# A change to a kernel

A Trainium2 kernel in Tile for eight cores. Each change is traced through the code before it is run; then its result is given, and at the end why.

## The inputs

From the reference program:

~~~python
kernel_name = 'mk_xattn_ffn_d1_seqx_r2_e051df'
~~~

The reference program's inputs, by name, type and shape, before any split over the cores:

~~~text
x: bfloat16 [8, 512, 512]
ctx_1024: bfloat16 [8, 512, 512]
L0_xattn_Wq: bfloat16 [512, 512]
L0_xattn_bq: bfloat16 [512]
L0_xattn_Wk: bfloat16 [512, 512]
L0_xattn_bk: bfloat16 [512]
L0_xattn_Wv: bfloat16 [512, 512]
L0_xattn_bv: bfloat16 [512]
L0_xattn_Wo: bfloat16 [512, 512]
L0_xattn_bo: bfloat16 [512]
L0_ffn_U1: bfloat16 [512, 128]
L0_ffn_V1: bfloat16 [128, 2048]
L0_ffn_b1: bfloat16 [2048]
L0_ffn_U2: bfloat16 [2048, 128]
L0_ffn_V2: bfloat16 [128, 512]
L0_ffn_b2: bfloat16 [512]
~~~

## The kernel

This version passes the check below.

~~~python
import math
import concourse.bass as bass
import concourse.tile as tile
from concourse import mybir
from concourse.libnrt import PhysicalAddress, logical_to_physical_core_id
from concourse.masks import make_identity
from concourse.replica_groups import get_dma_mask_from_physical
BF = mybir.dt.bfloat16
F32 = mybir.dt.float32
ALU = mybir.AluOpType
ACTF = mybir.ActivationFunctionType
POOL = mybir.EngineType.Pool
SP = mybir.EngineType.SP
ENGINES = {
    mybir.EngineType.PE, mybir.EngineType.Activation, mybir.EngineType.DVE, mybir.EngineType.Pool, mybir.EngineType.SP,
}
EPS = 1e-5
MOST = 1e30
def input_shard_spec():
    return {
        "x": (("core_a", "core_b", "hbm"), None, None),
        "ctx_1024": (("core_a", "core_b", "hbm"), None, None),
    }
def _phys(arm, rank):
    return logical_to_physical_core_id(arm.logical - arm.logical % 8 + rank, arm.node_id_4)
def kernel(tc, ins, outs):
    nc = tc.nc
    x, ctx = ins["x"], ins["ctx_1024"]
    Wq, bq = ins["L0_xattn_Wq"], ins["L0_xattn_bq"]
    Wk, bk = ins["L0_xattn_Wk"], ins["L0_xattn_bk"]
    Wv, bv = ins["L0_xattn_Wv"], ins["L0_xattn_bv"]
    Wo, bo = ins["L0_xattn_Wo"], ins["L0_xattn_bo"]
    U1, V1, b1 = ins["L0_ffn_U1"], ins["L0_ffn_V1"], ins["L0_ffn_b1"]
    U2, V2, b2 = ins["L0_ffn_U2"], ins["L0_ffn_V2"], ins["L0_ffn_b2"]
    out = outs[0]
    scale = 1.0 / math.sqrt(32.0)
    with (
        tc.sbuf_pool(name="const", bufs=1) as cp,
        tc.sbuf_pool(name="work", bufs=3) as wp,
        tc.psum_pool(name="ps", bufs=3) as psm,
    ):
        ctxT = cp.tile([128, 4, 512], BF, name="ctxT")
        wkT = cp.tile([128, 4, 512], BF, name="wkT")
        wqT = cp.tile([128, 4, 512], BF, name="wqT")
        wvT = cp.tile([128, 4, 512], BF, name="wvT")
        woT = cp.tile([128, 4, 512], BF, name="woT")
        xs = cp.tile([128, 4, 512], BF, name="xs")
        brow = cp.tile([24, 128], BF, name="brow")
        b1p = cp.tile([128, 128], BF, name="b1p")
        ind = cp.tile([128, 4, 4, 128], BF, name="ind")
        bvb = cp.tile([128, 512], BF, name="bvb")
        bob = cp.tile([128, 512], BF, name="bob")
        b2b = cp.tile([128, 512], BF, name="b2b")
        u1 = cp.tile([128, 4, 128], BF, name="u1")
        v1 = cp.tile([128, 2048], BF, name="v1")
        u2 = cp.tile([128, 16, 128], BF, name="u2")
        v2 = cp.tile([128, 512], BF, name="v2")
        ident = cp.tile([128, 128], BF, name="ident")
        mhalf = cp.tile([128, 4], F32, name="mhalf")
        zero = cp.tile([128, 512], BF, name="zero")
        junk = cp.tile([128, 8], F32, name="junk")
        vext = cp.tile([128, 4, 16, 33], BF, name="vext")
        bcol = cp.tile([128, 24], F32, name="bcol")
        xn = cp.tile([128, 4, 512], BF, name="xn")
        xnT = cp.tile([128, 4, 512], BF, name="xnT")
        mv = cp.tile([128, 4, 2], F32, name="mv")
        rstd = cp.tile([128, 4], F32, name="rstd")
        st = cp.tile([128, 4, 6], F32, name="st")
        KT = cp.tile([128, 4, 512], BF, name="KT")
        PA = cp.tile([128, 4, 3 * 512], BF, name="PA")
        PB = cp.tile([128, 4, 7 * 512], BF, name="PB")
        QT = cp.tile([128, 4, 512], BF, name="QT")
        xb = cp.tile([128, 4, 512], F32, name="xb")
        attnT = cp.tile([128, 4, 512], BF, name="attnT")
        res = cp.tile([128, 4, 512], BF, name="res")
        rl = cp.tile([128, 2, 4, 8, 1], F32, name="rl")
        x1 = cp.tile([128, 4, 512], F32, name="x1")
        x1b = cp.tile([128, 4, 512], F32, name="x1b")
        xn2 = cp.tile([128, 4, 512], BF, name="xn2")
        xn2T = cp.tile([128, 4, 4, 128], BF, name="xn2T")
        mv2 = cp.tile([128, 4, 2], F32, name="mv2")
        st2 = cp.tile([128, 4, 6], F32, name="st2")
        rs2 = cp.tile([128, 4], F32, name="rs2")
        P1 = cp.tile([128, 512], BF, name="P1")
        HT = cp.tile([128, 16, 512], BF, name="HT")
        Q2 = cp.tile([128, 512], BF, name="Q2")
        okm = cp.tile([128, 64], F32, name="okm")
        okb = cp.tile([128, 1], BF, name="okb")
        ones = cp.tile([128, 1], BF, name="ones")
        flag = cp.tile([1, 16], F32, name="flag")
        flags = cp.tile([1, 8, 16], F32, name="flags")
        fsum = cp.tile([1, 1], F32, name="fsum")
        fint = cp.tile([1, 1], mybir.dt.int32, name="fint")
        recv = [cp.tile([128, 7, 512], BF, name=f"recv{i}") for i in range(4)]
        def bcast(v):
            return v.rearrange("(o d) -> o d", o=1).broadcast_to([128, 512])
        def transposed(dst, src, lo, hi, eng=nc.sync):
            eng.dma_start_transpose(out=dst[:, :, lo:hi], in_=src[lo:hi, :])
        sched = tc.manual_schedule(engines=ENGINES)
        sched.__enter__()
        nc.vector.memset(b1p[:], 0.0)
        xr = x[0].rearrange("(a p) d -> p a d", p=128)
        nc.sync.dma_start(out=xs[:, 0:2], in_=xr[:, 0:2])
        nc.vector.memset(junk[:], 0.0)
        nc.vector.memset(zero[:], 0.0)
        nc.scalar.activation(out=junk[:], in_=junk[:], func=ACTF.Exp, scale=1.0)
        transposed(ctxT, ctx[0], 0, 256)
        nc.scalar.dma_start(out=brow[0:4, :], in_=bq.rearrange("(a b) -> a b", b=128))
        nc.scalar.dma_start(out=brow[4:8, :], in_=bk.rearrange("(a b) -> a b", b=128))
        nc.scalar.dma_start(out=brow[8:24, :], in_=b1.rearrange("(a b) -> a b", b=128))
        nc.scalar.dma_start(out=b1p[0:16, :], in_=b1.rearrange("(a b) -> a b", b=128))
        transposed(wkT, Wk, 0, 256)
        transposed(wqT, Wq, 0, 256)
        nc.sync.dma_start(out=xs[:, 2:4], in_=xr[:, 2:4])
        transposed(wkT, Wk, 256, 512)
        transposed(wqT, Wq, 256, 512)
        transposed(ctxT, ctx[0], 256, 512)
        transposed(wvT, Wv, 0, 512)
        nc.sync.dma_start(out=bvb[:], in_=bcast(bv))
        transposed(woT, Wo, 0, 512)
        nc.sync.dma_start(out=bob[:], in_=bcast(bo))
        nc.sync.dma_start(out=u1[:], in_=U1.rearrange("(a p) r -> p a r", p=128))
        nc.sync.dma_start(out=v1[:], in_=V1[:, :])
        nc.sync.dma_start(out=u2[:], in_=U2.rearrange("(a p) r -> p a r", p=128))
        nc.sync.dma_start(out=v2[:], in_=V2[:, :])
        nc.sync.dma_start(out=b2b[:], in_=bcast(b2))
        make_identity(nc, ident[:])
        nc.gpsimd.memset(mhalf[:], -0.5)
        nc.gpsimd.memset(ones[:], 1.0)
        nc.gpsimd.memset(vext[:, :, :, 32:33], 1.0)
        nc.gpsimd.memset(ind[:], 0.0)
        for _ in range(11):
            w = psm.tile([128, 512], F32, name="warm", tag="m")
            nc.tensor.matmul(w[:], lhsT=zero[:, 0:128], rhs=zero[:], start=True, stop=True)
        def bn1(a):
            nc.vector.bn_stats(out=st[:, a, :], in_=xs[:, a, :])
        def ln1(h):
            bn1(2 * h)
            bn1(2 * h + 1)
            rstd1(h)
        def rstd1(h):
            a2 = slice(2 * h, 2 * h + 2)
            for a in (2 * h, 2 * h + 1):
                nc.vector.bn_aggr(out=mv[:, a, :], in_=st[:, a, :])
            nc.vector.tensor_scalar(out=rstd[:, a2], in0=mv[:, a2, 1], scalar1=EPS, scalar2=None, op0=ALU.add)
            nc.gpsimd.tensor_tensor(out=rstd[:, a2], in0=rstd[:, a2], in1=mhalf[:, 0:2], op=ALU.pow)
        def ln1_apply(h):
            for a in (2 * h, 2 * h + 1):
                nc.vector.tensor_scalar(
                    out=xn[:, a, :], in0=xs[:, a, :], scalar1=mv[:, a, 0:1], scalar2=rstd[:, a : a + 1],
                    op0=ALU.subtract, op1=ALU.mult,
                )
        def x_transpose(a):
            pt = psm.tile([128, 4, 128], BF, name="ptx", tag="m")
            for d in range(4):
                nc.tensor.transpose(pt[:, d, :], xn[:, a, d * 128 : (d + 1) * 128], ident[:])
            nc.vector.tensor_copy(out=xnT[:, :, a * 128 : (a + 1) * 128], in_=pt[:])
        def proj(g, h, wT, src, dst, bofs, eng):
            p = psm.tile([128, 256], F32, name="pp", tag="m")
            cols = slice(h * 256, h * 256 + 256)
            for d in range(4):
                nc.tensor.matmul(
                    p[:], lhsT=wT[:, d, g * 128 : (g + 1) * 128], rhs=src[:, d, cols], start=(d == 0), stop=(d == 3)
                )
            bias = bcol[:, bofs + g : bofs + g + 1]
            if eng == "act":
                nc.scalar.activation(out=dst[:, g, cols], in_=p[:], func=ACTF.Identity, bias=bias, scale=1.0)
            else:
                nc.vector.tensor_scalar(out=dst[:, g, cols], in0=p[:], scalar1=bias, scalar2=None, op0=ALU.add)
        def K(g, h, eng="dve"):
            proj(g, h, wkT, ctxT, KT, 4, eng)
        def Q(g, h, eng="dve"):
            proj(g, h, wqT, xnT, QT, 0, eng)
        def V(kb):
            p = psm.tile([128, 16, 32], F32, name="pv", tag="m")
            for d in range(4):
                nc.tensor.matmul(
                    p[:], lhsT=ctxT[:, d, kb * 128 : (kb + 1) * 128], rhs=wvT[:, d, :], start=(d == 0), stop=(d == 3)
                )
            nc.vector.tensor_tensor(
                out=vext[:, kb, :, 0:32], in0=p[:], in1=bvb[:].rearrange("p (h e) -> p h e", e=32), op=ALU.add
            )
        po = [None] * 4
        pool = {"m": psm}
        def O(i, ds):
            q = slice(i * 128, (i + 1) * 128)
            if ds[0] == 0:
                po[i] = pool["o3" if i == 3 else "m"].tile(
                    [128, 512], F32, name="po", tag="q" if i == 3 else "m"
                )
            for d in ds:
                nc.tensor.matmul(po[i][:], lhsT=attnT[:, d, q], rhs=woT[:, d, :], start=(d == 0), stop=(d == 3))
        def res1(i):
            nc.vector.tensor_tensor(out=x1[:, i, :], in0=po[i][:], in1=xb[:, i, :], op=ALU.add)
        def bn2(i):
            nc.vector.bn_stats(out=st2[:, i, :], in_=x1[:, i, :])
        def rstd2(i):
            nc.vector.bn_aggr(out=mv2[:, i, :], in_=st2[:, i, :])
            r = rs2[:, i : i + 1]
            nc.vector.tensor_scalar(out=r, in0=mv2[:, i, 1:2], scalar1=EPS, scalar2=None, op0=ALU.add)
            nc.gpsimd.tensor_tensor(out=r, in0=r, in1=mhalf[:, 0:1], op=ALU.pow)
        def ln2(i):
            bn2(i)
            rstd2(i)
        def norm(i):
            nc.vector.tensor_scalar(
                out=xn2[:, i, :], in0=x1[:, i, :], scalar1=mv2[:, i, 0:1], scalar2=rs2[:, i : i + 1],
                op0=ALU.subtract, op1=ALU.mult,
            )
        def add_b2(i):
            nc.gpsimd.tensor_tensor(out=x1b[:, i, :], in0=x1[:, i, :], in1=b2b[:], op=ALU.add)
        def add_bo(a):
            nc.gpsimd.tensor_tensor(out=xb[:, a, :], in0=xs[:, a, :], in1=bob[:], op=ALU.add)
        def up_t(i):
            tp = psm.tile([128, 4, 128], BF, name="tpx", tag="m")
            for d in range(4):
                nc.tensor.transpose(tp[:, d, :], xn2[:, i, d * 128 : (d + 1) * 128], ident[:])
            nc.vector.tensor_copy(out=xn2T[:, i], in_=tp[:])
        def up(i):
            pu = psm.tile([128, 128], F32, name="pu", tag="m")
            for d in range(4):
                nc.tensor.matmul(pu[:], lhsT=u1[:, d, :], rhs=xn2T[:, i, d, :], start=(d == 0), stop=(d == 3))
            nc.vector.tensor_copy(out=P1[:, i * 128 : (i + 1) * 128], in_=pu[:])
        def hidden(i, cs, fold=True):
            c = slice(i * 128, (i + 1) * 128)
            for f4 in cs:
                ph = pool["h"].tile([128, 4, 128], F32, name="ph", tag="h")
                if fold:
                    nc.tensor.matmul(ph[:], lhsT=b1p[:], rhs=ind[:, f4], start=True, stop=False)
                for f in range(4):
                    ft = f4 * 4 + f
                    nc.tensor.matmul(
                        ph[:, f, :], lhsT=v1[:, ft * 128 : (ft + 1) * 128], rhs=P1[:, c],
                        start=not fold, stop=(f == 3 or not fold),
                    )
                if fold:
                    nc.scalar.activation(
                        out=HT[:, f4 * 4 : f4 * 4 + 4, c], in_=ph[:], func=ACTF.Gelu_apprx_tanh, scale=1.0
                    )
                else:
                    for f in range(4):
                        ft = f4 * 4 + f
                        nc.scalar.activation(
                            out=HT[:, ft, c], in_=ph[:, f, :], func=ACTF.Gelu_apprx_tanh,
                            bias=bcol[:, 8 + ft : 9 + ft], scale=1.0,
                        )
        def down(i):
            c = slice(i * 128, (i + 1) * 128)
            pq = psm.tile([128, 128], F32, name="pq", tag="m")
            for ft in range(16):
                nc.tensor.matmul(pq[:], lhsT=u2[:, ft, :], rhs=HT[:, ft, c], start=(ft == 0), stop=(ft == 15))
            nc.vector.tensor_copy(out=Q2[:, c], in_=pq[:])
        def fin(i):
            py = psm.tile([128, 512], F32, name="py", tag="m")
            nc.tensor.matmul(py[:], lhsT=Q2[:, i * 128 : (i + 1) * 128], rhs=v2[:], start=True, stop=True)
            nc.vector.tensor_tensor(out=res[:, i, :], in0=py[:], in1=x1b[:, i, :], op=ALU.add)
        def health_a():
            r = rl[:].rearrange("p a g c e -> p (a g c e)")
            nc.vector.tensor_scalar(out=okm[:], in0=r, scalar1=1.0 / MOST, scalar2=None, op0=ALU.is_ge)
            nc.vector.scalar_tensor_tensor(
                out=okm[:], in0=r, scalar=MOST, in1=okm[:], op0=ALU.is_le, op1=ALU.mult
            )
            with nc.allow_low_precision("counts up to 64 are exact in bf16"):
                nc.vector.reduce_sum(out=okb[:], in_=okm[:], axis=mybir.AxisListType.X)
        def health_b():
            p = psm.tile([1, 1], F32, name="pk", tag="m")
            nc.tensor.matmul(p[:], lhsT=okb[:], rhs=ones[:], start=True, stop=True)
            nc.vector.tensor_scalar(
                out=flag[:], in0=p[:].broadcast_to([1, 16]), scalar1=-1.0, scalar2=8192.0, op0=ALU.mult, op1=ALU.add
            )
        rounds = {
            0: [[(0, 0), (0, 1), (1, 1)], [(1, 0), (2, 0)], [(2, 1), (3, 1), (3, 0)]],
            1: [
                [(0, 2), (0, 0)], [(0, 3), (1, 3), (0, 1)], [(1, 2), (1, 0)], [(2, 2), (1, 1)],
                [(2, 3), (3, 3), (2, 0)], [(3, 2), (2, 1)], [(3, 0), (3, 1)],
            ],
        }
        place = {}
        for h, rs in rounds.items():
            for n, segs in enumerate(rs):
                o = n * 512
                for g, kb in segs:
                    q0 = max(kb * 128, h * 256)
                    place[h, g, kb] = (o, q0)
                    o += (h + 1) * 256 - q0
                assert o == (n + 1) * 512
        with (
            tc.psum_pool(name="pscore", bufs=1) as pss,
            tc.psum_pool(name="po", bufs=1) as pso,
        ):
            def S(h, n):
                sel(h, SE(h, n))
            def SE(h, n):
                P = PB if h else PA
                s = pss.tile([128, 4, 512], F32, name="s", tag="s")
                hi = 256 * (h + 1)
                diag = []
                for g, kb in rounds[h][n]:
                    o, q0 = place[h, g, kb]
                    if q0 == kb * 128:
                        diag.append(o)
                    o -= n * 512
                    for j in range(4):
                        nc.tensor.matmul(
                            s[:, j, o : o + hi - q0],
                            lhsT=KT[32 * j : 32 * j + 32, g, kb * 128 : (kb + 1) * 128],
                            rhs=QT[32 * j : 32 * j + 32, g, q0:hi],
                            start=True, stop=True,
                        )
                nc.scalar.activation(out=P[:, :, n * 512 : n * 512 + 512], in_=s[:], func=ACTF.Exp, scale=scale)
                return diag
            def sel(h, diag):
                P = PB if h else PA
                while diag:
                    lo = diag.pop(0)
                    w = 1
                    while diag and diag[0] == lo + w * 128:
                        diag.pop(0)
                        w += 1
                    d = P[:, :, lo : lo + w * 128].rearrange("p j (w q) -> p j w q", q=128)
                    nc.gpsimd.affine_select(
                        out=d, in_=d, pattern=[[0, 4], [0, w], [1, 128]], base=0, channel_multiplier=-1,
                        compare_op=ALU.is_ge, fill=0.0,
                    )
            def AV(g, h):
                ob = pso.tile([128, 264], F32, name="ob", tag="ob")
                P = PB if h else PA
                for b in range(2):
                    q = h * 256 + b * 128
                    at = []
                    for kb in range(2 * h + b + 1):
                        o, q0 = place[h, g, kb]
                        at.append((kb, o + q - q0))
                    for j in range(4):
                        c = (b * 4 + j) * 33
                        for n, (kb, o) in enumerate(at):
                            nc.tensor.matmul(
                                ob[:, c : c + 33], lhsT=P[:, j, o : o + 128], rhs=vext[:, kb, 4 * g + j, :],
                                start=(n == 0), stop=(n == len(at) - 1),
                            )
                a = wp.tile([128, 8, 32], BF, name="at")
                o3 = ob[:].rearrange("p (h e) -> p h e", e=33)
                r = rl[:, h, g]
                nc.vector.reciprocal(out=r, in_=o3[:, :, 32:33])
                nc.vector.tensor_tensor(out=a[:], in0=o3[:, :, 0:32], in1=r.broadcast_to([128, 8, 32]), op=ALU.mult)
                return a
            def T(g, h, a):
                tp = psm.tile([128, 2, 128], BF, name="tpa", tag="m")
                af = a[:].rearrange("p (b h) e -> p b (h e)", b=2)
                for b in range(2):
                    nc.tensor.transpose(tp[:, b, :], af[:, b, :], ident[:])
                nc.vector.tensor_copy(
                    out=attnT[:, g, h * 256 : h * 256 + 256].rearrange("p (b q) -> p b q", b=2), in_=tp[:]
                )
            ln1(0)
            nc.gpsimd.affine_select(
                out=ind[:], in_=ind[:], pattern=[[-4, 4], [-1, 4], [0, 128]], base=0, channel_multiplier=1,
                compare_op=ALU.not_equal, fill=1.0,
            )
            pt0 = psm.tile([128, 24], BF, name="pt0", tag="m")
            nc.tensor.transpose(pt0[:], brow[:], ident[0:24, 0:24])
            nc.vector.tensor_copy(out=bcol[:], in_=pt0[:])
            ln1_apply(0)
            K(0, 0, "act")
            x_transpose(0)
            x_transpose(1)
            K(1, 0, "act")
            Q(0, 0)
            Q(1, 0)
            bn1(2)
            m0 = SE(0, 0)
            K(2, 0)
            Q(2, 0)
            bn1(3)
            rstd1(1)
            sel(0, m0)
            ln1_apply(1)
            K(3, 0)
            Q(3, 0)
            S(0, 1)
            x_transpose(2)
            x_transpose(3)
            K(0, 1)
            K(1, 1)
            S(0, 2)
            Q(0, 1)
            V(0)
            Q(1, 1)
            S(1, 0)
            V(1)
            K(2, 1)
            a0 = AV(0, 0)
            add_bo(0)
            S(1, 1)
            a1 = AV(1, 0)
            V(2)
            T(0, 0, a0)
            a2 = AV(2, 0)
            add_bo(1)
            S(1, 2)
            Q(2, 1)
            T(1, 0, a1)
            a3 = AV(3, 0)
            K(3, 1)
            T(2, 0, a2)
            Q(3, 1)
            S(1, 3)
            T(3, 0, a3)
            V(3)
            O(0, range(4))
            res1(0)
            bn2(0)
            add_bo(2)
            S(1, 4)
            a0 = AV(0, 1)
            rstd2(0)
            O(1, range(4))
            res1(1)
            add_bo(3)
            S(1, 5)
            a1 = AV(1, 1)
            norm(0)
            T(0, 1, a0)
            up_t(0)
            bn2(1)
            S(1, 6)
            T(1, 1, a1)
            rstd2(1)
            up(0)
            a2 = AV(2, 1)
            norm(1)
            add_b2(0)
            add_b2(1)
            O(2, [0, 1])
            a3 = AV(3, 1)
            T(2, 1, a2)
        with (
            tc.psum_pool(name="ph", bufs=4, reuse_waits="tile") as phh,
            tc.psum_pool(name="pq", bufs=1, reuse_waits="tile") as pqp,
        ):
            pool["h"], pool["o3"] = phh, pqp
            hidden(0, [0], False)
            T(3, 1, a3)
            up_t(1)
            hidden(0, [1], False)
            O(2, [2, 3])
            res1(2)
            up(1)
            hidden(0, [2, 3], False)
            O(3, range(4))
            bn2(2)
            rstd2(2)
            res1(3)
            norm(2)
            bn2(3)
            hidden(1, [0, 1], False)
            down(0)
            up_t(2)
            rstd2(3)
            hidden(1, [2], False)
            up(2)
            norm(3)
            fin(0)
            hidden(1, [3])
            hidden(2, [0], False)
            up_t(3)
            hidden(2, [1], False)
            up(3)
            add_b2(2)
            add_b2(3)
            down(1)
            hidden(2, [2], False)
            hidden(2, [3], False)
            fin(1)
            health_a()
            hidden(3, [0], False)
            hidden(3, [1])
            down(2)
            hidden(3, [2])
            fin(2)
            health_b()
            hidden(3, [3])
            down(3)
            fin(3)
        def gather(cc, sems):
            for arm in tc.SwitchCoreId([POOL, SP], n=256):
                me = arm.logical % 8
                root = PhysicalAddress.from_phys(_phys(arm, 0), arm.node_id_4)
                if me == 0:
                    cc.wait_entry_barrier(synchronizes=[r[:] for r in recv])
                    inc = sum(
                        bin(get_dma_mask_from_physical(_phys(arm, r), arm.pa.phys)).count("1") for r in range(1, 8)
                    )
                    if len(sems) == 1:
                        cc.wait_inc(sems[0], 4 * inc, acquire=[r[:] for r in recv])
                    for i in range(4):
                        rows = slice(i * 128, (i + 1) * 128)
                        nc.sync.dma_start(out=out[0, rows, :], in_=res[:, i, :])
                        if len(sems) == 4:
                            cc.wait_inc(sems[i], inc, acquire=[recv[i][:]])
                        nc.sync.dma_start(out=out[1:8, rows, :].rearrange("r p d -> p r d"), in_=recv[i][:])
                else:
                    for i in range(4):
                        cc.remote_dma(
                            recv[i][:, me - 1, :], res[:, i, :], remote_sem=sems[i % len(sems)],
                            pid=root.pnc, routing_id=root.rid,
                            dma_engine_mask=get_dma_mask_from_physical(arm.pa.phys, root.phys),
                        )
        groups = [list(range(8))]
        with tc.collective(replica_groups=groups, shared_outs=[flags[:]] + [r[:] for r in recv], sems=5) as cc:
            gather(cc, cc.sems[0:4])
            cc.remote_dma_broadcast_einops(flags[:], flag[:], remote_sem=cc.sems[4], repeat="R p f -> S p R f")
            cc.wait_inc(cc.sems[4], 16, acquire=[flags[:]])
        nc.vector.reduce_sum(out=fsum[:], in_=flags[:, :, 0], axis=mybir.AxisListType.X)
        nc.vector.tensor_scalar(out=fint[:], in0=fsum[:], scalar1=0.5, scalar2=None, op0=ALU.is_ge)
        bad = nc.values_load(fint[0:1, 0:1], min_val=0, max_val=1)
        with tc.If(bad != 0, preferred_fallthrough_block=False):
            with (
                tc.psum_pool(name="fs", bufs=1) as fs,
                tc.psum_pool(name="fo", bufs=1) as fo,
            ):
                for b in range(4):
                    nk = (b + 1) * 128
                    qs = slice(b * 128, nk)
                    row = wp.tile([128, 16, 32], BF, name="row")
                    for g in range(4):
                        sc = fs.tile([128, 4, 512], F32, name="sc", tag="s")
                        for j in range(4):
                            nc.tensor.matmul(
                                sc[:, j, 0:nk], lhsT=QT[32 * j : 32 * j + 32, g, qs],
                                rhs=KT[32 * j : 32 * j + 32, g, 0:nk], start=True, stop=True,
                            )
                        sm = x1b
                        nc.vector.tensor_copy(out=sm[:, :, 0:nk], in_=sc[:, :, 0:nk])
                        nc.gpsimd.affine_select(
                            out=sm[:, :, qs], in_=sm[:, :, qs], pattern=[[0, 4], [-1, 128]], base=0,
                            channel_multiplier=1, compare_op=ALU.is_ge, fill=-3e38,
                        )
                        mx = wp.tile([128, 4], F32, name="mx")
                        nc.vector.reduce_max(out=mx[:], in_=sm[:, :, 0:nk], axis=mybir.AxisListType.X)
                        nc.vector.tensor_tensor(
                            out=sm[:, :, 0:nk], in0=sm[:, :, 0:nk],
                            in1=mx[:].rearrange("p (h o) -> p h o", o=1).broadcast_to([128, 4, nk]),
                            op=ALU.subtract,
                        )
                        pr = xn2
                        nc.scalar.activation(out=pr[:, :, 0:nk], in_=sm[:, :, 0:nk], func=ACTF.Exp, scale=scale)
                        ob = fo.tile([128, 4, 33], F32, name="fob", tag="o")
                        for j in range(4):
                            tp = psm.tile([128, 4, 128], BF, name="ftp", tag="m")
                            for kb in range(b + 1):
                                nc.tensor.transpose(tp[:, kb, :], pr[:, j, kb * 128 : (kb + 1) * 128], ident[:])
                            pT = wp.tile([128, 4, 128], BF, name="pT")
                            nc.vector.tensor_copy(out=pT[:, 0 : b + 1], in_=tp[:, 0 : b + 1])
                            for kb in range(b + 1):
                                nc.tensor.matmul(
                                    ob[:, j, :], lhsT=pT[:, kb, :], rhs=vext[:, kb, 4 * g + j, :],
                                    start=(kb == 0), stop=(kb == b),
                                )
                        r = wp.tile([128, 4, 1], F32, name="fr")
                        nc.vector.reciprocal(out=r[:], in_=ob[:, :, 32:33])
                        nc.vector.tensor_tensor(
                            out=row[:, 4 * g : 4 * g + 4, :], in0=ob[:, :, 0:32], in1=r[:].broadcast_to([128, 4, 32]),
                            op=ALU.mult,
                        )
                    tp = psm.tile([128, 4, 128], BF, name="ftr", tag="m")
                    rf = row[:].rearrange("p (g h) e -> p g (h e)", g=4)
                    for g in range(4):
                        nc.tensor.transpose(tp[:, g, :], rf[:, g, :], ident[:])
                    nc.vector.tensor_copy(out=attnT[:, :, qs], in_=tp[:])
            with (
                tc.psum_pool(name="fh", bufs=4) as fh,
                tc.psum_pool(name="fq", bufs=1) as fq,
            ):
                pool["h"], pool["o3"] = fh, fq
                for i in range(4):
                    O(i, range(4))
                    res1(i)
                    ln2(i)
                    add_b2(i)
                    norm(i)
                    up_t(i)
                    up(i)
                    hidden(i, range(4))
                    down(i)
                    fin(i)
            with tc.collective(replica_groups=groups, shared_outs=[r[:] for r in recv], sems=1) as cc:
                gather(cc, cc.sems)
        sched.__exit__(None, None, None)
~~~

## The check

Each version is built for the chip and then run in the instruction-level simulator with its race detector on. The run must end, and the outputs must be finite and agree with the reference within bounds. A version can fail by a data race, a semaphore race, a deadlock, NaN or inf, wrong values, a read of memory that it has not written, or a refusal by the build. The simulator fills memory that was never written with NaN and refuses most reads of bytes that still belong to an earlier tile. Tile gives a tile its slot at its first write; tiles of one tag take their slots in the order in which the code first writes them, while other ready work may be reordered; a deadlock over slots is found when the kernel is built.

## Change 1, to the kernel above

~~~diff
--- before.py
+++ after.py
@@ -45,7 +45,8 @@
         wvT = cp.tile([128, 4, 512], BF, name="wvT")
         woT = cp.tile([128, 4, 512], BF, name="woT")
         xs = cp.tile([128, 4, 512], BF, name="xs")
-        brow = cp.tile([24, 128], BF, name="brow")
+        brow = cp.tile([8, 128], BF, name="brow")
+        b1row = cp.tile([16, 128], BF, name="b1row")
         b1p = cp.tile([128, 128], BF, name="b1p")
         ind = cp.tile([128, 4, 4, 128], BF, name="ind")
         bvb = cp.tile([128, 512], BF, name="bvb")
@@ -105,12 +106,12 @@
         nc.vector.memset(zero[:], 0.0)
         nc.scalar.activation(out=junk[:], in_=junk[:], func=ACTF.Exp, scale=1.0)
         transposed(ctxT, ctx[0], 0, 256)
-        nc.scalar.dma_start(out=brow[0:4, :], in_=bq.rearrange("(a b) -> a b", b=128))
-        nc.scalar.dma_start(out=brow[4:8, :], in_=bk.rearrange("(a b) -> a b", b=128))
-        nc.scalar.dma_start(out=brow[8:24, :], in_=b1.rearrange("(a b) -> a b", b=128))
-        nc.scalar.dma_start(out=b1p[0:16, :], in_=b1.rearrange("(a b) -> a b", b=128))
-        transposed(wkT, Wk, 0, 256)
-        transposed(wqT, Wq, 0, 256)
+        make_identity(nc, ident[:])
+        nc.gpsimd.memset(mhalf[:], -0.5)
+        nc.gpsimd.memset(ones[:], 1.0)
+        nc.gpsimd.memset(vext[:, :, :, 32:33], 1.0)
+        nc.sync.dma_start(out=brow[0:4, :], in_=bq.rearrange("(a b) -> a b", b=128))
+        nc.sync.dma_start(out=brow[4:8, :], in_=bk.rearrange("(a b) -> a b", b=128))
         nc.sync.dma_start(out=xs[:, 2:4], in_=xr[:, 2:4])
         transposed(wkT, Wk, 256, 512)
         transposed(wqT, Wq, 256, 512)
@@ -118,16 +119,14 @@
         transposed(wvT, Wv, 0, 512)
         nc.sync.dma_start(out=bvb[:], in_=bcast(bv))
         transposed(woT, Wo, 0, 512)
+        nc.sync.dma_start(out=b1row[:], in_=b1.rearrange("(a b) -> a b", b=128))
+        nc.sync.dma_start(out=b1p[0:16, :], in_=b1.rearrange("(a b) -> a b", b=128))
         nc.sync.dma_start(out=bob[:], in_=bcast(bo))
         nc.sync.dma_start(out=u1[:], in_=U1.rearrange("(a p) r -> p a r", p=128))
         nc.sync.dma_start(out=v1[:], in_=V1[:, :])
         nc.sync.dma_start(out=u2[:], in_=U2.rearrange("(a p) r -> p a r", p=128))
         nc.sync.dma_start(out=v2[:], in_=V2[:, :])
         nc.sync.dma_start(out=b2b[:], in_=bcast(b2))
-        make_identity(nc, ident[:])
-        nc.gpsimd.memset(mhalf[:], -0.5)
-        nc.gpsimd.memset(ones[:], 1.0)
-        nc.gpsimd.memset(vext[:, :, :, 32:33], 1.0)
         nc.gpsimd.memset(ind[:], 0.0)
         for _ in range(11):
             w = psm.tile([128, 512], F32, name="warm", tag="m")
@@ -167,6 +166,10 @@
                 nc.scalar.activation(out=dst[:, g, cols], in_=p[:], func=ACTF.Identity, bias=bias, scale=1.0)
             else:
                 nc.vector.tensor_scalar(out=dst[:, g, cols], in0=p[:], scalar1=bias, scalar2=None, op0=ALU.add)
+        def bias_cols(rows, lo, n):
+            pt = psm.tile([128, n], BF, name="ptb", tag="m")
+            nc.tensor.transpose(pt[:], rows[:], ident[0:n, 0:n])
+            nc.vector.tensor_copy(out=bcol[:, lo : lo + n], in_=pt[:])
         def K(g, h, eng="dve"):
             proj(g, h, wkT, ctxT, KT, 4, eng)
         def Q(g, h, eng="dve"):
@@ -357,22 +360,20 @@
                 out=ind[:], in_=ind[:], pattern=[[-4, 4], [-1, 4], [0, 128]], base=0, channel_multiplier=1,
                 compare_op=ALU.not_equal, fill=1.0,
             )
-            pt0 = psm.tile([128, 24], BF, name="pt0", tag="m")
-            nc.tensor.transpose(pt0[:], brow[:], ident[0:24, 0:24])
-            nc.vector.tensor_copy(out=bcol[:], in_=pt0[:])
             ln1_apply(0)
             K(0, 0, "act")
             x_transpose(0)
             x_transpose(1)
+            bias_cols(brow, 0, 8)
             K(1, 0, "act")
+            bn1(2)
             Q(0, 0)
             Q(1, 0)
-            bn1(2)
+            bn1(3)
+            rstd1(1)
             m0 = SE(0, 0)
             K(2, 0)
             Q(2, 0)
-            bn1(3)
-            rstd1(1)
             sel(0, m0)
             ln1_apply(1)
             K(3, 0)
@@ -406,6 +407,7 @@
             Q(3, 1)
             S(1, 3)
             T(3, 0, a3)
+            bias_cols(b1row, 8, 16)
             V(3)
             O(0, range(4))
             res1(0)
~~~

### Trace

1. The diff, hunk by hunk.
 - Tiles: `brow` shrinks from [24, 128] to [8, 128]; a new `b1row` is [16, 128] BF in pool `cp`.
 - Load block: the three `brow` loads and the `b1p` load leave the scalar queue. The `bq` and `bk` loads go to `nc.sync`. `make_identity` and three gpsimd memsets move up. `transposed(wkT, Wk, 0, 256)` and `transposed(wqT, Wq, 0, 256)` are on minus lines.
 - Later loads: `b1row` and `b1p[0:16]` are loaded on sync after `woT`; the old positions of the identity and memsets are emptied.
 - Helper: `bias_cols(rows, lo, n)` takes a `psm` tile of tag `m`, transposes on the PE and copies to `bcol[:, lo:lo+n]`.
 - Score section: the `pt0` transpose and copy are removed; `bias_cols(brow, 0, 8)` comes after `x_transpose(1)`; `bn1(2)`, `bn1(3)` and `rstd1(1)` move up.
 - `bias_cols(b1row, 8, 16)` follows `T(3, 0, a3)`.

2. Space. `brow` and `b1row` hold 128 bf16 values per partition each, 256 bytes. The growth is one such tile. Adding the `cp` tiles by bytes gives roughly 195,000, and three slots each of `row`, `at`, `mx`, `pT` and `fr` add about 7,800. That stays near 203,000 against about 208 KiB (212,992 bytes), which the Trainium skill's SBUF page gives as usable. The margin is above 5 KiB, so space closes.

3. The moved DMAs. `brow[0:4]` takes four rows of 128 from `bq`, and `brow[4:8]` four from `bk`; both ranges fit [8, 128]. `b1row` takes sixteen rows, matching the 2048 values of `b1`. `nc.vector.memset(b1p[:], 0.0)` is still written before `b1p[0:16]` is loaded, and the overlap of the two writes is a dependency that Tile tracks. These loads neither cast nor accumulate, so moving them to the SP queue is legal.

4. The weight loads. Which lines now write `wkT`? The helper does `eng.dma_start_transpose(out=dst[:, :, lo:hi], in_=src[lo:hi, :])`. Before the change two calls covered `wkT`: 0 to 256 and 256 to 512. After it the load block reads: `transposed(ctxT, ctx[0], 0, 256)`, identity and memsets, the two `brow` loads, `xs[:, 2:4]`, `transposed(wkT, Wk, 256, 512)`, `transposed(wqT, Wq, 256, 512)`, then `ctxT` 256 to 512, `wvT` and `woT`. No plus line in any hunk brings back the call for 0 to 256. So `wkT[:, :, 0:256]` and `wqT[:, :, 0:256]` have no writer anywhere.

5. Who reads those bytes? `proj` uses `lhsT=wT[:, d, g * 128 : (g + 1) * 128]`. For g = 0 the columns are 0:128, for g = 1 they are 128:256; both lie in the unwritten half. For g = 2 and g = 3 they are 256:384 and 384:512, which are loaded. `K(0, 0, "act")` is the first reader, with d = 0 reading `wkT[:, 0, 0:128]`. `K(1, 0, "act")`, `Q(0, 0)`, `Q(1, 0)` and their h = 1 forms read the rest. The tile does have a slot by then, since the 256:512 load writes it, but these bytes were never written and the simulator has NaN there. No schedule can fill them. This is a certain fault.

6. The bias columns. Is `bcol` written before its first read? In `proj` the act branch has `bias = bcol[:, bofs + g : bofs + g + 1]` with `bofs` = 4 for `K`. `K(0, 0, "act")` thus reads `bcol[:, 4:5]`. In the changed order the calls are `ln1_apply(0)`, `K(0, 0, "act")`, `x_transpose(0)`, `x_transpose(1)`, `bias_cols(brow, 0, 8)`. Formerly `nc.vector.tensor_copy(out=bcol[:], in_=pt0[:])` stood before `K(0, 0)`. Now the only writers of `bcol` are the two `bias_cols` calls, and both come after this read in the code. Dependencies follow the order written, so the read cannot be made to wait for the later write; the later write instead becomes one that follows the read.

7. What the read of step 6 meets: Tile gives a tile its slot at its first write. At `K(0, 0, "act")` the tile `bcol` has had no write at all, so its read has no slot and no data behind it. This is a second certain fault, and it is visible as soon as the instruction is traced or scheduled, before any arithmetic. The later readers `K(1, 0, "act")`, `Q(0, 0)` and the rest come after `bias_cols(brow, 0, 8)` and use columns 0 to 7, which are covered.

8. The `b1` columns: `hidden(0, [0], False)` reads `bcol[:, 8 + ft : 9 + ft]`, ft from 0 to 3, and `hidden(0, [1], False)` and `hidden(0, [2, 3], False)` the rest up to ft 15, thus together columns 8 to 23. `bias_cols(b1row, 8, 16)` writes `bcol[:, 8:24]` in the earlier score section. This order closes.

9. `bias_cols` itself. `pt` is [128, n] BF in PSUM and `ident[0:n, 0:n]` matches n rows of input, for n = 8 and 16. The Trainium skill's PSUM page says that a transpose of 2-byte elements writes pairs into whole words; n is even with unit step, so each element lands at its own address. The copy out is on VectorE, which reads PSUM at any dtype. The `m` tag has three slots. At the first call the earlier `m` tiles (`pp`, `ptx`, `ptx`) each have their evacuation already written. At the second, `a3` is in SBUF and `tpa` has been copied out. No slot cycle appears.

10. The moved vector work. `bn1(2)` and `bn1(3)` read `xs[:, 2:4]`, loaded on sync earlier. `rstd1(1)` aggregates `st` rows 2 and 3 after both `bn1` calls, and `mhalf` is set by a gpsimd memset before it. `sel(0, m0)` now follows `rstd1(1)` on gpsimd with no shared bytes. `ln1_apply(1)` still comes after. This closes.

11. Gpsimd order: `make_identity`, `mhalf`, `ones` and the `vext` column of ones now precede the sync loads in the text, and all still precede their readers. The memset of `ind` remains before its `affine_select`. No semaphore in `gather` is touched.

12. Weighing. Two faults hold on every schedule, both met at `K(0, 0, "act")`: its matmul reads `wkT[:, d, 0:128]`, whose load was deleted, and its activation reads `bcol[:, 4:5]` before any write. The `bcol` read can be found first, since that tile has no slot; both are reads of unwritten memory. NaN reaching a value is the alternative label, should the simulator let the read through and object only to the result. The forecast is a failure by a read of memory never written.

Verdict before the run: it reads memory that it has not written, or goes out of bounds (chance of passing: 2 in 100).

### Result

The version read memory that it had not written, or went out of bounds.

~~~text
concourse.bass_interp.WorkerFailure: Worker process crashed during simulation: 1 (exit code 1), 2 (exit code 1), 3 (exit code 1), 4 (exit code 1), 5 (exit code 1), 6 (exit code 1), 7 (exit code 1), 8 (exit code 1)
Worker 1 raised RuntimeError: Attempt to read data for sbuf tensor wkT_104 (id: 7) accessed memory that's uninitialized
(The other workers' errors are in this exception's `raised`, and on stderr.)
~~~

## Trying a fix

Steps 4 and 5 found this: the message's `wkT_104` is tile `wkT`, whose columns 0:256 lost their load, as did those of `wqT`. Both loads must return. Step 6 found the same slip at `bcol`, so `bias_cols(brow, 0, 8)` must precede `K(0, 0, "act")`.

~~~diff
--- before.py
+++ after.py
@@ -113,4 +113,6 @@
         nc.sync.dma_start(out=brow[0:4, :], in_=bq.rearrange("(a b) -> a b", b=128))
         nc.sync.dma_start(out=brow[4:8, :], in_=bk.rearrange("(a b) -> a b", b=128))
+        transposed(wkT, Wk, 0, 256)
+        transposed(wqT, Wq, 0, 256)
         nc.sync.dma_start(out=xs[:, 2:4], in_=xr[:, 2:4])
         transposed(wkT, Wk, 256, 512)
@@ -362,8 +364,8 @@
             )
             ln1_apply(0)
+            bias_cols(brow, 0, 8)
             K(0, 0, "act")
             x_transpose(0)
             x_transpose(1)
-            bias_cols(brow, 0, 8)
             K(1, 0, "act")
             bn1(2)
~~~

The two loads again cover all 512 columns of `wkT` and `wqT`, and `bcol` columns 0 to 7 are written before `K(0, 0, "act")`; columns 8 to 23 still come before `hidden`. The patch adds no tile. The early `ptb` tile stands where `pt0` stood and is copied out at once, so three slots of tag `m` suffice. A small risk remains that the moved statistics or the `b1row` transpose hide a further fault. Chance of passing: 94 in 100.

The patched version passed the check.

The run confirms that the two restored loads and the earlier `bias_cols(brow, 0, 8)` together pass; neither was run alone, nor was the version run on a chip. The patch cures. It gives up the later place of the bias transpose. "must precede `K(0, 0, "act")`" is stricter than needed: only the activation of that call reads `bcol`, so splitting `proj` so that only its evacuation follows `bias_cols` might keep the later place. "stands where `pt0` stood" is false: `pt0` stood before `ln1_apply(0)`, the early `ptb` after it.

## Why change 1 failed

The deciding rule is the check's: a matmul may not read bytes never written. In the kernel before the change, `transposed(wkT, Wk, 0, 256)` and its `wqT` twin, together with the 256 to 512 calls, covered all 512 columns, and the copy into `bcol` stood before `K(0, 0, "act")`.

A chip would be harmed too, by the code: the projections for g = 0 and 1 would use whatever bytes SBUF held, and the fallback under `tc.If` reuses the same `QT` and `KT`. That is not run.

The trace in hindsight. Steps 4 and 5 decided it. The second fault of step 6, `bcol` read before any write, is real in the code, but no run shows it: the message stops at `wkT`. The patched version lacks it, since `bias_cols(brow, 0, 8)` precedes `K(0, 0, "act")`.

Step 7, "visible as soon as the instruction is traced or scheduled, before any arithmetic", is not borne out: the build went through and the simulator raised the error. Step 12, "The `bcol` read can be found first", did not come true: `wkT` was reported. Both rested on a guess about the tools.

Step 11, "now precede the sync loads in the text", is false: `xs[:, 0:2]` and `transposed(ctxT, ctx[0], 0, 256)` stand before `make_identity`. In step 10, "`sel(0, m0)` now follows `rstd1(1)`" describes nothing new: it followed it before the change as well.

To carry over. When a change reorders a block of loads, match every removed load against an added one and check that the slices still cover all columns the matmuls read. When a producer such as the bias transpose moves later, check each earlier consumer of its tile.
